# Per-pair copy of the value slices moved from GpSimd to SBUF-to-SBUF DMAs issued by the sync engine, with the orderings that GpSimd's waits carried restated on the tensor engine

A Trainium2 kernel in raw Bass, reviewed for correctness before it was run.

## The reference

~~~python
import numpy as np
import jax
import jax.numpy as jnp
def _softmax(x, axis=-1):
    return jax.nn.softmax(x, axis=axis)
def _gelu(x):
    return jax.nn.gelu(x, approximate=True)
def _silu(x):
    return jax.nn.silu(x)
def _sigmoid(x):
    return jax.nn.sigmoid(x)
def _layernorm(x, axis=-1, eps=1e-05):
    m = jnp.mean(x, axis=axis, keepdims=True)
    v = jnp.var(x, axis=axis, keepdims=True)
    return (x - m) / jnp.sqrt(v + eps)
def _scatter_add(tgt, idx, src, axis=0):
    return tgt.at[idx].add(src)
def _segment_sum(src, seg, n):
    return jax.ops.segment_sum(src, seg, n)
kernel_name = 'mk_vit_tower_d1_tok_img1024_r4_af52ec'
def setup_inputs(seed: int=0):
    np.random.seed(seed)
    _w = jnp.asarray
    def _rec_inputs():
        import jax
        import jax.numpy as jnp
        _rk = jax.random.key(seed)
        x = -0.00016672 + 0.999947 * jax.random.normal(jax.random.fold_in(_rk, 1), (16, 3, 96, 96), jnp.float32)
        return x
    x = _rec_inputs()
    def _L0_tok_setup():
        import jax, jax.numpy as jnp
        import numpy as np
        IMG = 96
        PATCH = 16
        C_IN = 3
        EMBED = 256
        NPH = IMG // PATCH
        NUM_PATCHES = NPH * NPH
        PATCH_DIM = PATCH * PATCH * C_IN
        key = jax.random.key(seed)
        k_x, k_w, k_b, k_cls, k_pos = jax.random.split(key, 5)
        x = jax.random.normal(k_x, (64, C_IN, IMG, IMG), dtype=jnp.float32)
        W = jax.random.normal(k_w, (EMBED, PATCH_DIM), dtype=jnp.float32) * (1.0 / np.sqrt(PATCH_DIM))
        b = jax.random.normal(k_b, (EMBED,), dtype=jnp.float32) * 0.01
        cls_token = jax.random.normal(k_cls, (1, 1, EMBED), dtype=jnp.float32) * 0.02
        pos_embed = jax.random.normal(k_pos, (1, NUM_PATCHES + 1, EMBED), dtype=jnp.float32) * 0.02
        return {'x': x, 'W': W, 'b': b, 'cls_token': cls_token, 'pos_embed': pos_embed}
    _L0_tok_all = _L0_tok_setup()
    _L0_tok_in = {k: v for k, v in _L0_tok_all.items() if k in ('W', 'b', 'cls_token', 'pos_embed')}
    del _L0_tok_all
    def _L0_attn_setup():
        import jax, jax.numpy as jnp
        import numpy as np
        B, S, D = (2, 512, 256)
        H, DH = (16, 64)
        N_CTX = 512
        IGNORE = -100000.0
        key = jax.random.key(seed)
        ks = jax.random.split(key, 6)
        scale = 0.02
        return {'x': jax.random.normal(ks[0], (B, S, D), dtype=jnp.float32), 'W_Q': jax.random.normal(ks[1], (H, DH, D), dtype=jnp.float32) * scale, 'W_K': jax.random.normal(ks[2], (H, DH, D), dtype=jnp.float32) * scale, 'W_V': jax.random.normal(ks[3], (H, DH, D), dtype=jnp.float32) * scale, 'W_O': jax.random.normal(ks[4], (H, D, DH), dtype=jnp.float32) * scale, 'b_Q': jnp.zeros((H, DH), dtype=jnp.float32), 'b_K': jnp.zeros((H, DH), dtype=jnp.float32), 'b_V': jnp.zeros((H, DH), dtype=jnp.float32), 'b_O': jnp.zeros((D,), dtype=jnp.float32)}
    _L0_attn_all = _L0_attn_setup()
    _L0_attn_in = {k: v for k, v in _L0_attn_all.items() if k in ('W_Q', 'W_K', 'W_V', 'W_O', 'b_Q', 'b_K', 'b_V', 'b_O')}
    del _L0_attn_all
    def _L0_ffn_setup():
        import jax, jax.numpy as jnp
        import numpy as np
        EPS = 1e-05
        def _quantize(W):
            gamma = jnp.mean(jnp.abs(W))
            return jnp.clip(jnp.round(W / (gamma + EPS)), -1.0, 1.0)
        key = jax.random.key(seed)
        k_x, k_w1, k_b1, k_w2, k_b2 = jax.random.split(key, 5)
        n_embd = 256
        d_ff = 4 * n_embd
        B, S = (4, 1024)
        bound1 = 1.0 / np.sqrt(n_embd)
        bound2 = 1.0 / np.sqrt(d_ff)
        x = jax.random.normal(k_x, (B, S, n_embd), dtype=jnp.float32)
        W1 = jax.random.uniform(k_w1, (d_ff, n_embd), jnp.float32, -bound1, bound1)
        b1 = jax.random.uniform(k_b1, (d_ff,), jnp.float32, -bound1, bound1)
        W2 = jax.random.uniform(k_w2, (n_embd, d_ff), jnp.float32, -bound2, bound2)
        b2 = jax.random.uniform(k_b2, (n_embd,), jnp.float32, -bound2, bound2)
        return {'x': x, 'W1': W1, 'b1': b1, 'W2': W2, 'b2': b2}
    _L0_ffn_all = _L0_ffn_setup()
    _L0_ffn_in = {k: v for k, v in _L0_ffn_all.items() if k in ('W1', 'b1', 'W2', 'b2')}
    del _L0_ffn_all
    return {'x': x, 'L0_tok_W': _L0_tok_in['W'], 'L0_tok_b': _L0_tok_in['b'], 'L0_tok_cls_token': _L0_tok_in['cls_token'], 'L0_tok_pos_embed': _L0_tok_in['pos_embed'], 'L0_attn_W_Q': _L0_attn_in['W_Q'], 'L0_attn_W_K': _L0_attn_in['W_K'], 'L0_attn_W_V': _L0_attn_in['W_V'], 'L0_attn_W_O': _L0_attn_in['W_O'], 'L0_attn_b_Q': _L0_attn_in['b_Q'], 'L0_attn_b_K': _L0_attn_in['b_K'], 'L0_attn_b_V': _L0_attn_in['b_V'], 'L0_attn_b_O': _L0_attn_in['b_O'], 'L0_ffn_W1': _L0_ffn_in['W1'], 'L0_ffn_b1': _L0_ffn_in['b1'], 'L0_ffn_W2': _L0_ffn_in['W2'], 'L0_ffn_b2': _L0_ffn_in['b2']}
def reference(x, L0_tok_W, L0_tok_b, L0_tok_cls_token, L0_tok_pos_embed, L0_attn_W_Q, L0_attn_W_K, L0_attn_W_V, L0_attn_W_O, L0_attn_b_Q, L0_attn_b_K, L0_attn_b_V, L0_attn_b_O, L0_ffn_W1, L0_ffn_b1, L0_ffn_W2, L0_ffn_b2):
    import jax
    import jax.numpy as jnp
    def _L0_tok_ref(x, W, b, cls_token, pos_embed):
        import jax, jax.numpy as jnp
        import numpy as np
        IMG = 96
        PATCH = 16
        C_IN = 3
        EMBED = 256
        NPH = IMG // PATCH
        NUM_PATCHES = NPH * NPH
        PATCH_DIM = PATCH * PATCH * C_IN
        B, C, H, Wd = x.shape
        nph, npw = (H // PATCH, Wd // PATCH)
        patches = x.reshape(B, C, nph, PATCH, npw, PATCH)
        patches = patches.transpose(0, 2, 4, 1, 3, 5)
        patches = patches.reshape(B, nph * npw, C * PATCH * PATCH)
        proj = jnp.einsum('bnd,ed->bne', patches, W) + b
        cls = jnp.broadcast_to(cls_token, (B, 1, cls_token.shape[-1]))
        out = jnp.concatenate([cls, proj], axis=1) + pos_embed
        return out
    def _L0_attn_ref(x, W_Q, W_K, W_V, W_O, b_Q, b_K, b_V, b_O):
        import jax, jax.numpy as jnp
        import numpy as np
        B, S, D = (2, 512, 256)
        H, DH = (16, 64)
        N_CTX = 512
        IGNORE = -100000.0
        attn_scale = jnp.sqrt(jnp.asarray(DH, dtype=x.dtype))
        q = jnp.einsum('ihm,bpm->bpih', W_Q, x) + b_Q
        k = jnp.einsum('ihm,bpm->bpih', W_K, x) + b_K
        v = jnp.einsum('ihm,bpm->bpih', W_V, x) + b_V
        attn_scores = jnp.einsum('bpih,bqih->bipq', q, k) / attn_scale
        qs, ks_ = (attn_scores.shape[-2], attn_scores.shape[-1])
        mask = jnp.tril(jnp.ones((qs, ks_), dtype=bool))
        attn_scores = jnp.where(mask, attn_scores, jnp.asarray(IGNORE, dtype=attn_scores.dtype))
        attn_matrix = jax.nn.softmax(attn_scores, axis=-1)
        z = jnp.einsum('bpih,biqp->bqih', v, attn_matrix)
        out = jnp.einsum('idh,bqih->bqd', W_O, z) + b_O
        return out
    def _L0_ffn_ref(x, W1, b1, W2, b2):
        import jax, jax.numpy as jnp
        import numpy as np
        EPS = 1e-05
        def _quantize(W):
            gamma = jnp.mean(jnp.abs(W))
            return jnp.clip(jnp.round(W / (gamma + EPS)), -1.0, 1.0)
        Wq1 = _quantize(W1)
        Wq2 = _quantize(W2)
        h = jax.nn.relu(jnp.einsum('bsd,fd->bsf', x, Wq1) + b1)
        out = jnp.einsum('bsf,df->bsd', h, Wq2) + b2
        return out
    h = _L0_tok_ref(x, L0_tok_W, L0_tok_b, L0_tok_cls_token, L0_tok_pos_embed)
    h = h + _L0_attn_ref(_layernorm(h, axis=-1), L0_attn_W_Q, L0_attn_W_K, L0_attn_W_V, L0_attn_W_O, L0_attn_b_Q, L0_attn_b_K, L0_attn_b_V, L0_attn_b_O)
    h = h + _L0_ffn_ref(_layernorm(h, axis=-1), L0_ffn_W1, L0_ffn_b1, L0_ffn_W2, L0_ffn_b2)
    return h
_drawn_inputs = setup_inputs
def setup_inputs(seed=0):
    import zlib
    import numpy as np
    out = dict(_drawn_inputs(seed))
    spreads = {'L0_attn_b_Q': (0.0, 0.8),
     'L0_attn_b_K': (0.0, 2.0),
     'L0_attn_b_V': (0.0, 0.1),
     'L0_attn_b_O': (0.0, 0.1)}
    factors = {'L0_tok_b': 5.327,
     'L0_attn_W_Q': 8.0,
     'L0_attn_W_K': 8.0,
     'L0_ffn_b1': 21.545,
     'L0_ffn_b2': 64.0}
    for name, (base, spread) in spreads.items():
        noise = np.random.default_rng([zlib.crc32(name.encode()), seed]).standard_normal(out[name].shape)
        drawn = base * np.exp(spread * noise) if base else spread * noise
        out[name] = jnp.asarray(drawn.astype(out[name].dtype))
    for name, factor in factors.items():
        out[name] = (out[name] * factor).astype(out[name].dtype)
    return out
~~~

## The kernel before

This version passed the check below.

Parts that the change does not touch are left out, as marked.

~~~python
import concourse.bass as bass
from concourse import mybir
from contextlib import ExitStack
from itertools import zip_longest
F32 = mybir.dt.float32
F32R = mybir.dt.float32r
ALU = mybir.AluOpType
ACT = mybir.ActivationFunctionType
AX = mybir.AxisListType
IMAGES, SEQ, DIM = 16, 37, 256
TOKENS = IMAGES * SEQ
PATCH_DIM = 3 * 16 * 16
KP = PATCH_DIM // 128
KD = DIM // 128
HEADS, HEAD_DIM = 16, 64
PAIRS = HEADS // 2
FF = 1024
FT = FF // 128
TILES = [(t, min(128, TOKENS - t)) for t in range(0, TOKENS, 128)]
NT = len(TILES)
PER_GROUP = 128 // SEQ
GROUP = PER_GROUP * SEQ
GROUPS = [(g, min(GROUP, TOKENS - g)) for g in range(0, TOKENS, GROUP)]
NG = len(GROUPS)
UNITS = 2 * NG
UW = GROUP + 1
HALF = TOKENS // 2
ZHALF = [(0, 3 * GROUP), (3 * GROUP, TOKENS)]
FFN_CHUNKS = [(0, 256, 0, 2), (256, TOKENS, 2, NT)]
PASSES_AT = [(3, 2), (2, 2), (2, 2), (2, 2), (2, 2), (1, 2), (0, 0)]
VALUES_AT = 3
SPLIT_AT = (1, 2)
EARLY = 4
QUERIES_AT, KEYS_AT = (1, 3), (4, 5)
EPS = 1e-5
SCALE = float(HEAD_DIM) ** -0.5
HIDDEN_KEY = -1e5 / SCALE
OTHER_IMAGE = -1e30
def vit_block(nc, xw, wqk, wv, wo, w1, w2, bias_cols, bias_rows, tok_bias, cls, pos, out):
    with ExitStack() as ctx:
        def sb(name, shape, dt=F32):
            return ctx.enter_context(nc.sbuf_tensor(name, shape, dt))
        def overlay(*specs):
# ... lines 44 to 50 left out
            for i, spec in enumerate(specs):
                if i != held:
                    with nc.sbuf_tensor(*spec) as tensors[i]:
                        pass
            tensors[held] = sb(*specs[held])
            return [tensors[i] for i in range(len(specs))]
        def sem(name):
            return ctx.enter_context(nc.semaphore(name))
        XW = [128, KP, TOKENS + DIM]
        xw_sb, attn = overlay(("xw_sb", XW, F32), ("attn", [128, 3 * UNITS * UW], F32))
        xw_hi, z_hi = overlay(("xw_hi", XW, F32R), ("z_hi", [128, PAIRS * TOKENS], F32R))
        xw_lo, V, h_lo = overlay(("xw_lo", XW, F32R), ("V", [128, NG, FF], F32), ("h_lo", [128, FT, TOKENS], F32R))
        wqk_sb, h_hi = overlay(("wqk_sb", [128, (PAIRS + 1) * KD * 256], F32), ("h_hi", [128, FT, TOKENS], F32R))
        wv_sb = sb("wv_sb", [128, KD, FF])
# ... lines 65 to 92 left out
        XC = GROUP * NG
        xn_hi, xn_lo = sb("xn_hi", [128, KD, XC], F32R), sb("xn_lo", [128, KD, XC], F32R)
        V = V[0:GROUP, :, :]
        Vp = [sb(f"Vp{n}", [GROUP, NG, 128]) for n in range(2)]
        HR = max(b - a for a, b, _, _ in FFN_CHUNKS)
        qk, late = overlay(("qk", [128, 4 * TOKENS], F32), ("late", [128, 2 * HR + NT * DIM], F32))
        QT = [qk[:, n * TOKENS:(n + 1) * TOKENS] for n in (0, 1)]
        KT = [qk[:, n * TOKENS:(n + 1) * TOKENS] for n in (2, 3)]
# ... lines 101 to 103 left out
        P = [by_unit[:, 0], by_unit[:, 1]]
        SM = by_unit[:, 2]
# ... lines 106 to 108 left out
        PT = [pt[:, n * 2 * UW:(n + 1) * 2 * UW].rearrange("p (h q) -> p h q", h=2) for n in range(2)]
        B = [ctx.enter_context(nc.psum_tensor(f"bank{n}", [128, 512], F32)) for n in range(8)]
        S_BANK, T_BANK, Z_BANK, J_BANK = B[0:2], B[2:4], B[4:6], B[6:8]
        XT_BANK = [B[6:8], [B[3], B[5]]]
        O_BANK = [B[6], B[7], B[0], B[1], B[2]]
        U_BANK = [B[4], B[6], B[7]]
        D_BANK = [B[0], B[1], B[2], B[3], B[5]]
# ... lines 116 to 133 left out
        wqh_done, wq_ready = sem("wqh_done"), sem("wq_ready")
        abs_done, total_done, gam_done, gate_done, gate_ready = (
            sem(n) for n in ("abs_done", "total_done", "gam_done", "gate_done", "gate_ready"))
        below_done, wff_ready = sem("below_done"), sem("wff_ready")
        v_done = sem("v_done")
        va_ready, vd_ready = sem("va_ready"), sem("vd_ready")
        vp_ready = sem("vp_ready")
        proj_done = sem("proj_done")
        q_ready, k_ready = sem("q_ready"), sem("k_ready")
        s_done, sm_ready, exp_done = sem("s_done"), sem("sm_ready"), sem("exp_done")
        inv_ready, p_ready = sem("inv_ready"), sem("p_ready")
        t_done = sem("t_done")
        pt_ready = [sem("pt_even_ready"), sem("pt_odd_ready")]
        z_done, z_ready = [sem("z0_done"), sem("z1_done")], [sem("z0_ready"), sem("z1_ready")]
        zh_done = [sem("zh0_done"), sem("zh1_done")]
        hb0_ready, hb1_ready = sem("hb0_ready"), sem("hb1_ready")
        o_done = sem("o_done")
        f1_done, relu_done, hh_done, ff_ready = sem("f1_done"), sem("relu_done"), sem("hh_done"), sem("ff_ready")
        f2_done, y_ready, stored = sem("f2_done"), sem("y_ready"), sem("stored")
        block = ctx.enter_context(nc.Block())
        def cols_of(group_units, j):
            return cols[:, bass.ds(group_units * 8 + j, 1)]
        def steps(eng, step):
            step(0, 0)
            with eng.Fori(0, PAIRS // 2 - 1) as twice:
                step(twice * 2 + 1, 1)
                step(twice * 2 + 2, 0)
            step(PAIRS - 1, 1)
            step(PAIRS, 0)
        def count(eng, value):
            if not isinstance(value, int):
                eng.lower_val(value)
            return value
        def has(j, lo, hi):
            return lo <= j < hi if isinstance(j, int) else True
        @block.sync
        def _(sp):
            for k in range(KP):
                sp.dma_start(xw_sb[:, k, :], xw[k]).then_inc(ld_xw[k], 16)
            sp.dma_start(pos_sb[:, :], pos).then_inc(ld_small, 16)
            sp.dma_start(first_sb[0:1, :], cls).then_inc(ld_small, 16)
            sp.dma_start(first_sb[1:SEQ, :], tok_bias.broadcast_to([SEQ - 1, DIM])).then_inc(ld_small, 16)
            sp.dma_start(wv_sb[:, :, :], wv).then_inc(ld_wv, 16)
            sp.dma_start(cols[:, :], bias_cols).then_inc(ld_cols, 16)
            sp.dma_start(rows[:, :], bias_rows.broadcast_to([128, 2 * DIM])).then_inc(ld_rows, 16)
            sp.dma_start(w1_sb[:, :], w1).then_inc(ld_w1, 16)
            sp.dma_start(w2_sb[:, :], w2).then_inc(ld_w2, 16)
            sp.dma_start(wqk_sb[:, 0:PAIRS * KD * 256], wqk).then_inc(ld_wqk, 16)
            sp.dma_start(wo_sb[:, :], wo).then_inc(ld_wo, 16)
            for i, (t, n) in enumerate(TILES):
                sp.wait_ge(y_ready, i + 1)
                sp.dma_start(out[t:t + n, :], y[0:n, i, :]).then_inc(stored, 16)
            sp.wait_ge(stored, 16 * NT)
        @block.gpsimd
        def _(pool):
            pool.memset(onehot[:, :].bitcast(F32), 0.0).then_inc(filled, 1)
            pool.memset(ident[:, :], 0.0).then_inc(filled, 1)
            pool.memset(mask[:, :], 0.0).then_inc(filled, 1)
            pool.memset(power[:, :], -0.5).then_inc(filled, 1)
            pool.wait_ge(filled, 4)
            pool.affine_select(out=onehot[:, :], in_=onehot[:, :].bitcast(F32), compare_op=ALU.not_equal, fill=1.0, base=0,
                               pattern=[[0, IMAGES], [-1, SEQ]], channel_multiplier=1).then_inc(consts_ready, 1)
            pool.affine_select(out=ident[:, :], in_=ident[:, :], compare_op=ALU.not_equal, fill=1.0, base=0,
                               pattern=[[-1, 128]], channel_multiplier=1).then_inc(consts_ready, 1)
            mk = mask[:, 0:GROUP]
            pool.affine_select(out=mk, in_=mk, compare_op=ALU.is_ge, fill=HIDDEN_KEY, base=0,
                               pattern=[[-1, GROUP]], channel_multiplier=1).then_inc(filled, 1)
            pool.wait_ge(filled, 5)
            pool.affine_select(out=mk, in_=mk, compare_op=ALU.is_ge, fill=OTHER_IMAGE, base=0,
                               pattern=[[-SEQ, PER_GROUP], [0, SEQ]], channel_multiplier=1).then_inc(filled, 1)
            pool.wait_ge(filled, 6)
            pool.affine_select(out=mk, in_=mk, compare_op=ALU.is_ge, fill=OTHER_IMAGE, base=SEQ - 1,
                               pattern=[[SEQ, PER_GROUP], [0, SEQ]], channel_multiplier=-1).then_inc(consts_ready, 1)
            def inverse_root(i, rs):
                pool.wait_ge(ve_ready, i + 1)
                t = i % NT
                n = TILES[t][1]
                pool.tensor_tensor(rs[0:n, t:t + 1], ve[0:n, t:t + 1], power[0:n, :], ALU.pow).then_inc(pow_done, 1)
            for i in range(NT):
                inverse_root(i, rs0)
            pool.wait_ge(ld_rows, 16)
            for i, (t, n) in enumerate(TILES):
                pool.wait_ge(h_ready, i + 1)
                pool.wait_ge(xn_done, i + 1)
                pool.tensor_tensor(h0[0:n, i, :], h0[0:n, i, :], rows[0:n, 0:DIM], ALU.add).then_inc(hb0_ready, 1)
            pool.wait_ge(wff_ready, 2)
            pool.wait_ge(woh_done, 1)
            pool.tensor_tensor(wo_lo[:, :], wo_sb[:, :], wo_hi[:, :].bitcast(F32),
                               ALU.subtract).then_inc(wo_ready, 1)
            def step(j, par):
                if has(j, 0, PAIRS):
                    if isinstance(j, int) and j == 0:
                        pool.wait_ge(va_ready, NG)
                        pool.wait_ge(vd_ready, NG)
                    if has(j, 2, PAIRS):
                        pool.wait_ge(z_ready[1], j)
                    pool.tensor_copy(Vp[par][:, :, :], V[:, :, bass.ds(j * 128, 128)]).then_inc(vp_ready, 1)
                    for half, units, n in ((0, slice(0, 6), GROUP), (1, slice(6, 10), GROUP), (1, slice(10, 12), SEQ)):
                        pool.wait_ge(inv_ready, 2 * j + half + 1)
                        pool.wait_ge(exp_done, 12 * j + units.stop)
                        p = P[par][0:n, units, 0:n]
                        pool.tensor_tensor(p, p, rinv[0:n, units].unsqueeze(2).broadcast_to(list(p.shape)),
                                           ALU.mult).then_inc(p_ready, 1)
            steps(pool, step)
            for i, (t, n) in enumerate(TILES):
                inverse_root(NT + i, rs1)
            for i, (t, n) in enumerate(TILES):
                pool.wait_ge(h_ready, NT + i + 1)
                pool.wait_ge(xn_done, NT + i + 1)
                pool.tensor_tensor(h1[0:n, i, :], h1[0:n, i, :], rows[0:n, DIM:2 * DIM], ALU.add).then_inc(hb1_ready, 1)
        def transposed_hi(act, i):
            t, n = TILES[i % NT]
            act.wait_ge(xt_done, i + 1)
            bank = XT_BANK[i // NT][i % 2]
            act.activation(xn_hi[:, :, t:t + n], bank[:, 0:2 * 128].rearrange("p (k t) -> p k t", k=2)[:, :, 0:n],
                           ACT.Copy, scale=-0.5).then_inc(xh_done, 1)
        def relus(act, c, f0, f1):
            t0, t1, _, _ = FFN_CHUNKS[c]
            for f in range(f0, f1):
                act.wait_ge(f1_done, c * FT + f + 1)
                if c * FT + f >= 2:
                    act.wait_ge(ff_ready, c * FT + f - 1)
                act.activation(hr[f % 2][:, 0:t1 - t0], U_BANK[(c * FT + f) % 3][:, 0:t1 - t0], ACT.Relu,
                               bias=cols[:, 24 + f:25 + f]).then_inc(relu_done, 1)
        @block.scalar
        def _(act):
            for k in range(KP):
                act.wait_ge(ld_xw[k], 16)
                act.activation(xw_hi[:, k, :], xw_sb[:, k, :], ACT.Copy).then_inc(xwh_done, 1)
            act.wait_ge(ld_wv, 16)
            for k in range(KD):
                act.activation(wv_hi[:, k, :], wv_sb[:, k, :], ACT.Copy).then_inc(wvh_done, 1)
            for i, (t, n) in enumerate(TILES):
                act.wait_ge(stat_done, i + 1)
                act.activation(h0[0:n, i, :], B[i][0:n, 0:DIM], ACT.Copy).then_inc(h_ready, 1)
                if i >= 2:
                    transposed_hi(act, i - 2)
            for m in range(2):
                act.wait_ge((ld_w1, ld_w2)[m], 16)
                if m:
                    act.wait_ge(abs_done, m)
                else:
                    act.wait_ge(wv_ready, KD)
                act.activation(below, (w1_sb, w2_sb)[m][:, :], ACT.Abs,
                               accum_out=absum[:, m:m + 1]).then_inc(abs_done, 1)
            def values_a(g):
                act.wait_ge(v_done, 2 * g + 1)
                act.activation(V[:, g, 0:512], B[(2 * g) % 4][0:GROUP, :], ACT.Copy).then_inc(va_ready, 1)
            for g in range(NG - 1):
                if g < 2:
                    transposed_hi(act, NT - 2 + g)
                values_a(g)
            def queries(j, par, c):
                n = count(act, 4 * j + c + 1)
                act.wait_ge(ld_cols, 16)
                act.wait_ge(proj_done, n)
                act.activation(QT[par][:, c * HALF:(c + 1) * HALF], J_BANK[c][:, 0:HALF], ACT.Identity,
                               bias=cols_of(0, j)).then_inc(q_ready, 1)
            queries(0, 0, 0)
# ... lines 293 to 296 left out
            def attended_hi(j, half):
                a, b = ZHALF[half]
                n = count(act, j + 1)
                act.wait_ge(ld_cols, 16)
                act.wait_ge(z_done[half], n)
                act.activation(z_hi[:, bass.ds(j * TOKENS + a, b - a)], Z_BANK[half][:, 0:b - a], ACT.Identity,
                               bias=cols_of(2, j)).then_inc(zh_done[half], 1)
            def step(j, par):
                for g, (t, n) in enumerate(GROUPS):
                    if has(j, 1, PAIRS + 1) and g % 2:
                        act.wait_ge(t_done, 6 * (j - 1) + g + 1)
                        act.activation(PT[1][0:n, :, 0:n],
                                       T_BANK[1][0:n, 0:2 * UW].rearrange("p (h q) -> p h q", h=2)[:, :, 0:n],
                                       ACT.Copy).then_inc(pt_ready[1], 1)
                    if g in QUERIES_AT and has(j, 0, PAIRS - 1):
                        queries(j + 1, 1 - par, QUERIES_AT.index(g))
                    if has(j, 0, PAIRS):
                        for h in range(2):
                            u = 2 * g + h
                            act.wait_ge(sm_ready, 12 * j + u + 1)
                            act.activation(P[par][0:n, u, 0:n], SM[0:n, u, 0:n], ACT.Exp, bias=nmax[0:n, u:u + 1],
                                           scale=-1.0, accum_out=rsum[0:n, u:u + 1]).then_inc(exp_done, 1)
                    if isinstance(j, int) and j == 0 and g == VALUES_AT:
                        values_a(NG - 1)
                    if g == 4 and has(j, 1, PAIRS + 1):
                        attended_hi(j - 1, 0)
                if has(j, 1, PAIRS + 1):
                    attended_hi(j - 1, 1)
            steps(act, step)
            for i in range(NT - 2):
                transposed_hi(act, NT + i)
# ... lines 328 to 343 left out
        def _(dve):
# ... lines 345 to 349 left out
            dve.memset(rsum[:, :], 1.0).then_inc(zeros_ready, 1)
            for n, free in enumerate((*pt_ready, *z_ready)):
                dve.memset(rinv[:, n:n + 1], 1.0).then_inc(free, 1)
            for k in range(KP):
# ... lines 354 to 367 left out
            def variance(i, src):
                t = i % NT
                n = TILES[t][1]
                dve.wait_ge(emb_done if i < NT else h_ready, i + 1)
                dve.bn_stats(stat[0:n, t, :], src).then_inc(stat_done, 1)
                yield
# ... lines 374 to 379 left out
            def normalise(i, h, rs, rt):
# ... lines 381 to 390 left out
                if i < NT:
                    dve.wait_ge(h_ready, i + 1)
                else:
                    dve.wait_ge(xt_done, i - NT + 1)
                dve.tensor_scalar(xn[0:n, t, :], h[0:n, t, :], mv[0:n, t, 0:1], w,
                                  ALU.subtract, ALU.mult).then_inc(xn_done, 1)
                yield
            def together(*chains):
                for parts in zip_longest(*chains):
                    pass
            def transposed_lo(i):
                t, n = TILES[i % NT]
                dve.wait_ge(xh_done, i + 1)
                src = XT_BANK[i // NT][i % 2][:, 0:2 * 128].rearrange("p (k t) -> p k t", k=2)[:, :, 0:n]
                dve.scalar_tensor_tensor(xn_lo[:, :, t:t + n], src, -0.5, xn_hi[:, :, t:t + n].bitcast(F32),
                                         ALU.mult, ALU.subtract).then_inc(xn_ready, 1)
            def split_pair(j, par):
                src = wqk_sb[:, bass.ds(j * (KD * 256), KD * 256)]
                dve.tensor_copy(wqk_hi[par][:, :], src).then_inc(wqh_done, 1)
                yield
                dve.wait_ge(wqh_done, j + 1)
                dve.tensor_tensor(wqk_lo[par][:, :], src, wqk_hi[par][:, :].bitcast(F32),
                                  ALU.subtract).then_inc(wq_ready, 1)
                yield
            for i in range(NT + 1):
                together(*([variance(i, B[i][0:TILES[i][1], 0:DIM])] if i < NT else []),
                         *([normalise(i - 1, h0, rs0, rt0)] if i else []))
                if 2 <= i < NT:
                    transposed_lo(i - 2)
            def ternary(m):
                src, dst = ((w1_sb, w1q), (w2_sb, w2q))[m]
                if m == 0:
                    dve.wait_ge(abs_done, 2)
                else:
                    dve.wait_ge(wff_ready, 1)
                dve.tensor_scalar(below, src[:, :], gate[:, 2 + m:3 + m], None, ALU.is_lt).then_inc(below_done, 1)
# ... lines 427 to 429 left out
            def values_b(g):
                dve.wait_ge(v_done, 2 * g + 2)
                dve.tensor_copy(V[:, g, 512:1024], B[(2 * g + 1) % 4][0:GROUP, :]).then_inc(vd_ready, 1)
            for g in range(NG - 1):
                if g < 2:
                    transposed_lo(NT - 2 + g)
# ... lines 436 to 439 left out
                if g == 1:
                    dve.wait_ge(total_done, 1)
                    dve.tensor_scalar(gate[:, 0:2], Z_BANK[0][:, 0:2], 1.0 / (DIM * FF), EPS,
                                      ALU.mult, ALU.add).then_inc(gam_done, 1)
                    dve.wait_ge(gam_done, 1)
                    dve.tensor_scalar(gate[:, 2:4], gate[:, 0:2], -0.5, None, ALU.mult).then_inc(gate_done, 1)
                    dve.wait_ge(gate_done, 1)
                    dve.tensor_scalar(gate[:, 0:2], gate[:, 0:2], 0.5, None, ALU.mult).then_inc(gate_ready, 1)
                    dve.wait_ge(gate_ready, 1)
                if g in (1, 2):
                    ternary(g - 1)
            def keys(j, par, c):
                dve.wait_ge(proj_done, 4 * j + c + 3)
                if isinstance(j, int) and j == 0 and c == 0:
                    dve.wait_ge(ld_cols, 16)
                dve.tensor_scalar(KT[par][:, c * HALF:(c + 1) * HALF], J_BANK[c][:, 0:HALF],
                                  cols_of(1, j), None, ALU.add).then_inc(k_ready, 1)
            keys(0, 0, 0)
            keys(0, 0, 1)
            def inverse_sums(j, half):
                u = slice(6 * half, 6 * half + 6)
                dve.wait_ge(exp_done, 12 * j + 6 * half + 6)
                if has(j, 1, PAIRS):
                    dve.wait_ge(p_ready, 3 * j - 2 + 2 * half)
                dve.reciprocal(rinv[:, u], rsum[:, u]).then_inc(inv_ready, 1)
            def masked_scores(j, g):
                t, n = GROUPS[g]
                for h in range(2):
                    u = 2 * g + h
                    if has(j, 1, PAIRS):
                        dve.wait_ge(exp_done, 12 * (j - 1) + u + 1)
                    n_done = count(dve, 12 * j + u + 1)
                    dve.wait_ge(consts_ready, 3)
                    dve.wait_ge(s_done, n_done)
# ... lines 474 to 477 left out
            def even_transposed(j, g):
                n = GROUPS[g][1]
                dve.wait_ge(t_done, 6 * j + g + 1)
                dve.tensor_copy(PT[0][0:n, :, 0:n],
                                T_BANK[0][0:n, 0:2 * UW].rearrange("p (h q) -> p h q", h=2)[:, :, 0:n]
                                ).then_inc(pt_ready[0], 1)
            def step(j, par):
                split = iter(())
                for g in range(NG):
                    if g in (2, 4) and has(j, 1, PAIRS + 1):
                        even_transposed(j - 1, g)
                    if has(j, 0, PAIRS):
                        masked_scores(j, g)
                    if g == SPLIT_AT[0] and has(j, 0, PAIRS - 1):
                        dve.wait_ge(proj_done, 4 * (j + 1))
                        if has(j, 0, PAIRS - 2):
                            split = split_pair(j + 2, par)
                    if g in SPLIT_AT:
                        next(split, None)
                    if g in KEYS_AT and has(j, 0, PAIRS - 1):
                        keys(j + 1, 1 - par, KEYS_AT.index(g))
                    if g == 4 and has(j, 1, PAIRS + 1):
                        attended_lo(j - 1, 0)
                    if g == 3 and has(j, 0, PAIRS):
                        inverse_sums(j, 0)
                    if g == VALUES_AT and isinstance(j, int) and j == 0:
                        values_b(NG - 1)
                if has(j, 0, PAIRS):
                    inverse_sums(j, 1)
                    even_transposed(j, 0)
                if has(j, 1, PAIRS + 1):
                    attended_lo(j - 1, 1)
            def attended_lo(j, half):
                a, b = ZHALF[half]
                at = bass.ds(j * TOKENS + a, b - a)
                n = count(dve, j + 1)
                dve.wait_ge(ld_cols, 16)
                dve.wait_ge(zh_done[half], n)
                dve.scalar_tensor_tensor(z_lo[:, at], Z_BANK[half][:, 0:b - a], cols_of(2, j), z_hi[:, at].bitcast(F32),
                                         ALU.add, ALU.subtract).then_inc(z_ready[half], 1)
            steps(dve, step)
            def residual(i):
                t, n = TILES[i]
# ... lines 521 to 539 left out
        def _(pe):
            mm = nc.tensor.matmul
            def finish(passes):
                for _ in passes:
                    pass
            def embed(i, k):
                t, n = TILES[i]
                for m, (a, b) in enumerate(((xw_hi, xw_hi), (xw_hi, xw_lo), (xw_lo, xw_hi))):
                    mm(B[i][0:n, 0:DIM], a[:, k, t:t + n], b[:, k, TOKENS:], start=(k == 0 and m == 0), stop=False)
            def transposes(i):
                t, n = TILES[i % NT]
# ... lines 551 to 558 left out
            def values(g):
                for half in range(2):
                    if 2 * g + half >= 4:
                        pe.wait_ge((va_ready, vd_ready)[half], g - 1)
                    c = slice(half * 512, half * 512 + 512)
                    terms = [(k, a, b) for k in range(KD) for a, b in ((xn_hi, wv_hi), (xn_hi, wv_lo), (xn_lo, wv_hi))]
# ... lines 565 to 588 left out
            pe.wait_ge(h_ready, NT)
            for g in range(NG - 1):
                pe.wait_ge(xn_ready, min(NT, g + 1))
                finish(values(g))
                if g < 2:
                    transposes(NT - 2 + g)
                if g == 1:
                    pe.wait_ge(abs_done, 2)
                    mm(Z_BANK[0][:, 0:2], ones[:, :], absum[:, :], start=True, stop=True).then_inc(total_done, 1)
            def projection(j, par):
                for c in range(4):
                    what, half = c // 2, c % 2
                    if c == 0:
                        pe.wait_ge(wq_ready, j + 1)
                    if what:
                        pe.wait_ge(q_ready, 2 * j + half + 1)
                    elif has(j, 1, PAIRS):
                        pe.wait_ge(k_ready, 2 * j + half - 1)
                    tok = slice(half * HALF, (half + 1) * HALF)
                    terms = [(k, a, b) for k in range(KD) for a, b in
                             ((wqk_hi[par], xn_hi), (wqk_hi[par], xn_lo), (wqk_lo[par], xn_hi))]
                    for m, (k, a, b) in enumerate(terms):
                        w = slice(k * 256 + what * 128, k * 256 + what * 128 + 128)
                        last = mm(J_BANK[half][:, 0:HALF], a[:, w], b[:, k, tok],
                                  start=(m == 0), stop=(m == len(terms) - 1))
                        if m == len(terms) - 1:
                            last.then_inc(proj_done, 1)
                        yield
            finish(projection(0, 0))
            def scores(j, par, g):
                t, n = GROUPS[g]
                if g == 0:
                    pe.wait_ge(q_ready, 2 * j + 2)
                    pe.wait_ge(k_ready, 2 * j + 2)
                for h in range(2):
                    if g >= 1 or has(j, 1, PAIRS):
                        read = count(pe, 12 * j + 2 * g + h - 1)
                        if g == NG - 1:
                            pe.wait_ge(ld_cols, 16)
                        pe.wait_ge(sm_ready, read)
                    elif h == 0:
                        pe.wait_ge(va_ready, NG - 1)
                        pe.wait_ge(vd_ready, NG - 1)
                    d = slice(64 * h, 64 * h + 64)
                    mm(S_BANK[h][0:n, 0:n], QT[par][d, t:t + n], KT[par][d, t:t + n],
                       start=True, stop=True).then_inc(s_done, 1)
            def probs_transposed(j, par, g):
                t, n = GROUPS[g]
                divided = count(pe, 3 * j + (1, 1, 1, 2, 2, 3)[g])
                read = count(pe, 3 * j + g // 2 + 1)
                pe.wait_ge(consts_ready, 2)
                if g in (0, 3, 5):
                    pe.wait_ge(p_ready, divided)
                if g >= 2 or has(j, 1, PAIRS):
                    pe.wait_ge(pt_ready[g % 2], read)
                for h in range(2):
                    last = nc.tensor.transpose(T_BANK[g % 2][0:n, h * UW:h * UW + n], P[par][0:n, 2 * g + h, 0:n],
                                               ident[0:n, 0:n])
                last.then_inc(t_done, 1)
            def attend(j, par, g):
                t, n = GROUPS[g]
                half, at = g // 3, t - ZHALF[g // 3][0]
                if g == 0:
                    pe.wait_ge(vp_ready, j + 1)
                if g == 0 and isinstance(j, int) and j == 0:
                    pe.wait_ge(gam_done, 1)
                if g % 3 == 0 and has(j, 1, PAIRS):
                    pe.wait_ge(z_ready[half], j + 1)
                here = count(pe, 3 * j + g // 2 + 2)
                if g == NG - 1:
                    pe.wait_ge(ld_cols, 16)
                pe.wait_ge(pt_ready[g % 2], here)
                for h in range(2):
                    last = mm(Z_BANK[half][64 * h:64 * h + 64, at:at + n], Vp[par][0:n, g, 64 * h:64 * h + 64],
                              PT[g % 2][0:n, h, 0:n], start=True, stop=True)
                if g % 3 == 2:
                    last.then_inc(z_done[half], 1)
            def output(i, pairs):
                t, n = TILES[i]
                for j in pairs:
                    if j == 0:
                        pe.wait_ge(wo_ready, 1)
                        if i == 0:
                            pe.wait_ge(k_ready, 2 * PAIRS)
                        if i == 2:
                            pe.wait_ge(sm_ready, UNITS * PAIRS)
                        if i == 4:
                            pe.wait_ge(pt_ready[0], 3 * PAIRS + 1)
                    pe.wait_ge(z_ready[0], j + 2)
                    if t + n > ZHALF[0][1]:
                        pe.wait_ge(z_ready[1], j + 2)
                    tok, w = slice(j * TOKENS + t, j * TOKENS + t + n), slice(j * DIM, (j + 1) * DIM)
                    for m, (a, b) in enumerate(((z_hi, wo_hi), (z_hi, wo_lo), (z_lo, wo_hi))):
                        last = mm(O_BANK[i][0:n, 0:DIM], a[:, tok], b[:, w],
                                  start=(j == 0 and m == 0), stop=(j == PAIRS - 1 and m == 2))
                        if j == PAIRS - 1 and m == 2:
                            last.then_inc(o_done, 1)
                        yield
            def step(j, par):
                last_values = values(NG - 1) if isinstance(j, int) and j == 0 else iter(())
                if has(j, 0, PAIRS - 1):
                    passes = projection(j + 1, 1 - par)
                elif j == PAIRS - 1:
                    passes = (p for i in range(2) for p in output(i, range(PAIRS - 3)))
                else:
                    passes = (p for i, pairs in ((0, range(PAIRS - 3, PAIRS - 1)), (1, range(PAIRS - 3, PAIRS - 1)),
                                                 (2, range(PAIRS - 1))) for p in output(i, pairs))
                for g in range(NG + 1):
                    for _ in range(PASSES_AT[g][0]):
                        next(passes, None)
                    if g < NG and has(j, 1, PAIRS + 1):
                        probs_transposed(j - 1, 1 - par, g)
                    if not has(j, 0, PAIRS):
                        for _ in range(3):
                            next(passes, None)
                    if g >= 1 and has(j, 1, PAIRS + 1):
                        attend(j - 1, 1 - par, g - 1)
                    if g < NG and has(j, 0, PAIRS):
                        scores(j, par, g)
                    for _ in range(4):
                        next(last_values, None)
                    for _ in range(PASSES_AT[g][1]):
                        next(passes, None)
                if not has(j, 0, PAIRS - 1):
                    for _ in passes:
                        pass
            steps(pe, step)
            def up(c, f):
                t0, t1, _, i1 = FFN_CHUNKS[c]
                n = c * FT + f
                if f == 0:
                    pe.wait_ge(xn_ready, NT + i1)
                if n >= 3:
                    pe.wait_ge(relu_done, n - 2)
                terms = [(k, b) for k in range(KD) for b in (xn_hi, xn_lo)]
                for m, (k, b) in enumerate(terms):
                    last = mm(U_BANK[n % 3][:, 0:t1 - t0], w1q[:, k * FF + f * 128:k * FF + f * 128 + 128], b[:, k, t0:t1],
                              start=(m == 0), stop=(m == len(terms) - 1))
                last.then_inc(f1_done, 1)
            def down(i):
                t, n = TILES[i]
                pe.wait_ge(ff_ready, FT if i < FFN_CHUNKS[0][3] else 2 * FT)
                if i < 3:
                    pe.wait_ge(h_ready, NT + 3 + i)
                for f in range(FT):
                    for m, a in enumerate((h_hi, h_lo)):
                        last = mm(D_BANK[i][0:n, 0:DIM], a[:, f, t:t + n], w2q[:, f * DIM:(f + 1) * DIM],
                                  start=(f == 0 and m == 0), stop=(f == FT - 1 and m == 1))
                        if f == FT - 1 and m == 1:
                            last.then_inc(f2_done, 1)
                        yield
            finish(output(0, range(PAIRS - 1, PAIRS)))
            finish(output(1, range(PAIRS - 1, PAIRS)))
            finish(output(2, range(PAIRS - 1, PAIRS)))
            pe.wait_ge(pt_ready[1], 3 * PAIRS + 1)
            transposes(NT)
            finish(output(3, range(PAIRS)))
            transposes(NT + 1)
            finish(output(4, range(PAIRS)))
            transposes(NT + 2)
            pe.wait_ge(wff_ready, 2)
            for f in range(FT):
                up(0, f)
                if f % 4 == 3:
                    transposes(NT + 3 + f // 4)
            downs = (p for i in range(FFN_CHUNKS[0][3]) for p in down(i))
            for f in range(FT):
                up(1, f)
                for _ in range(7 if f >= 3 else 0):
                    next(downs, None)
            finish(downs)
            for i in range(FFN_CHUNKS[0][3], NT):
                finish(down(i))
def kernel(**inputs):
    import numpy as np
# ... lines 764 to 790 left out
    args = [nc.dram_tensor(f"in_{n}", a.shape, mybir.dt.from_np(a.dtype), kind="ExternalInput").ap()
            for n, a in arrays.items()]
    out = nc.dram_tensor("out", (TOKENS, DIM), F32, kind="ExternalOutput").ap()
# ... lines 794 to 797 left out
~~~

## The change

The GpSimd engine spends part of every head pair copying the pair's 128 value columns into `Vp`, ahead of the softmax division that the tensor engine waits for. The change gives that copy to DMAs issued by the otherwise idle sync engine, in the same `steps` loop, with `vp_ready` now counted in sixteens. GpSimd's old waits for the last value group also protected PSUM banks that the transposes reuse, so the tensor engine now waits for `va_ready`, `vd_ready` and `gam_done` itself at the end of pair 0.

~~~diff
--- before.py
+++ after.py
@@ -179,8 +179,19 @@
             sp.dma_start(w1_sb[:, :], w1).then_inc(ld_w1, 16)
             sp.dma_start(w2_sb[:, :], w2).then_inc(ld_w2, 16)
             sp.dma_start(wqk_sb[:, 0:PAIRS * KD * 256], wqk).then_inc(ld_wqk, 16)
             sp.dma_start(wo_sb[:, :], wo).then_inc(ld_wo, 16)
+            def step(j, par):
+                if has(j, 0, PAIRS):
+                    read, copied = count(sp, j), count(sp, 16 * j)
+                    sp.wait_ge(va_ready, NG)
+                    if has(j, 1, PAIRS):
+                        sp.wait_ge(z_ready[1], read)
+                        sp.wait_ge(vp_ready, copied)
+                    else:
+                        sp.wait_ge(vd_ready, NG)
+                    sp.dma_start(Vp[par][:, :, :], V[:, :, bass.ds(j * 128, 128)]).then_inc(vp_ready, 16)
+            steps(sp, step)
             for i, (t, n) in enumerate(TILES):
                 sp.wait_ge(y_ready, i + 1)
                 sp.dma_start(out[t:t + n, :], y[0:n, i, :]).then_inc(stored, 16)
             sp.wait_ge(stored, 16 * NT)
@@ -221,14 +232,8 @@
             pool.tensor_tensor(wo_lo[:, :], wo_sb[:, :], wo_hi[:, :].bitcast(F32),
                                ALU.subtract).then_inc(wo_ready, 1)
             def step(j, par):
                 if has(j, 0, PAIRS):
-                    if isinstance(j, int) and j == 0:
-                        pool.wait_ge(va_ready, NG)
-                        pool.wait_ge(vd_ready, NG)
-                    if has(j, 2, PAIRS):
-                        pool.wait_ge(z_ready[1], j)
-                    pool.tensor_copy(Vp[par][:, :, :], V[:, :, bass.ds(j * 128, 128)]).then_inc(vp_ready, 1)
                     for half, units, n in ((0, slice(0, 6), GROUP), (1, slice(6, 10), GROUP), (1, slice(10, 12), SEQ)):
                         pool.wait_ge(inv_ready, 2 * j + half + 1)
                         pool.wait_ge(exp_done, 12 * j + units.stop)
                         p = P[par][0:n, units, 0:n]
@@ -648,11 +653,9 @@
             def attend(j, par, g):
                 t, n = GROUPS[g]
                 half, at = g // 3, t - ZHALF[g // 3][0]
                 if g == 0:
-                    pe.wait_ge(vp_ready, j + 1)
-                if g == 0 and isinstance(j, int) and j == 0:
-                    pe.wait_ge(gam_done, 1)
+                    pe.wait_ge(vp_ready, 16 * (j + 1))
                 if g % 3 == 0 and has(j, 1, PAIRS):
                     pe.wait_ge(z_ready[half], j + 1)
                 here = count(pe, 3 * j + g // 2 + 2)
                 if g == NG - 1:
@@ -709,10 +712,13 @@
                         next(last_values, None)
                     for _ in range(PASSES_AT[g][1]):
                         next(passes, None)
                 if not has(j, 0, PAIRS - 1):
-                    for _ in passes:
-                        pass
+                    finish(passes)
+                if isinstance(j, int) and j == 0:
+                    pe.wait_ge(va_ready, NG)
+                    pe.wait_ge(vd_ready, NG)
+                    pe.wait_ge(gam_done, 1)
             steps(pe, step)
             def up(c, f):
                 t0, t1, _, i1 = FFN_CHUNKS[c]
                 n = c * FT + f
~~~

## The check

The check is the build for the chip, then a run in the instruction-level simulator with its race detector on. The run must end, and the outputs must be finite and agree with the reference within bounds. The ways it can end:

A. it passes
B. a data race: two accesses to the same memory (SBUF, PSUM or DRAM) that nothing orders, a PSUM bank conflict among them
C. a semaphore race: a wait that different increments can meet, or an increment or clear that is not ordered with a wait and can change what the wait sees
D. deadlock or hang: instructions wait on each other for ever, whether the build finds the cycle, the simulator stops, or the run times out
E. NaN or inf turns up in an output or on the way
F. wrong values: finite, but they differ from the reference by more than the check allows
G. a read of memory that was never written or still holds another tile's data, or an access out of bounds
H. the build refuses the kernel: no space, an operand or instruction that the hardware rules do not allow, or a check of the builder such as low-precision accumulation
I. the chip stops the program with an error

## The review, before the run

Sizes: GROUP = 111, NG = 6, PAIRS = 8. The loop covers j = 1..6, and j = 0, 7 and 8 are unrolled. At j = 8 `has(j, 0, PAIRS)` is false, so the sync engine issues exactly eight copies and `vp_ready` ends at 128.

**Semaphore `vp_ready`.** The Trainium skill's page "DMA: Bandwidth & Descriptors" says that only the full sixteen means the data landed, and that two DMAs in flight on one semaphore can satisfy a wait early. Here copy j is issued after `sp.wait_ge(vp_ready, copied)` with copied = 16j, so only one is in flight. `pe.wait_ge(vp_ready, 16 * (j + 1))` can be met only once copy j is complete. No GpSimd increment of 1 is left in the shown code.

**Reads of `V`.** Copy 0 waits for `va_ready` and `vd_ready` at NG, so both halves of all six groups are written. Later copies follow on the same sequencer. `V` shares bytes with `h_lo`. The last copy reaches 128 before `attend(7)`, which precedes every `up` matmul and thus every ReLU and `h_lo` write.

**Reuse of `Vp[par]`.** Copy j overwrites what `attend(j-2)` read. `z_ready[1]` starts at 1 from the `rinv` memset, and `attended_lo(j-2, 1)` raises it to j, so `sp.wait_ge(z_ready[1], read)` with read = j is exact. At j = 1 the other buffer is fresh and the value 1 suffices.

**Orderings lost with GpSimd's waits.** This place deserves the least trust.
- `values(5)` writes B[2] and B[3], which are also `T_BANK`. The first transpose was formerly held until ACT and DVE had read them, through `p_ready`. The new waits for `va_ready` and `vd_ready` at NG stand at the end of pair 0, and `probs_transposed(0)` first runs in step 1.
- `gam_done` protects `Z_BANK[0]`, first rewritten by `attend(0)` in step 1. The earlier wait covers it.
- GpSimd no longer waits for `z_ready[1]` before dividing `P[par]`. ACT's exps at step j follow its step j-1 wait at g = 5 for `t_done` = 6(j-2)+6, so all transposes of pair j-2 have read `P[par]`. GpSimd then waits for `exp_done`.
- `rinv` is still kept by `inv_ready` one way and `p_ready` 3j-2+2·half the other.

**Deadlock.** The new tensor-engine wait needs `values_a(5)` and `values_b(5)`, both in step 0 at g = 3. They need `v_done` 11 and 12. `values(5)` has 12 passes, issued four per g, so they are out by g = 2. The 24 projection passes for pair 1 and all scores of pair 0 also precede the wait. Nothing ACT or DVE needs before g = 3 comes from step 1. Copy j needs `attended_lo(j-2, 1)`, which belongs to step j-1, while `attend(j)` is in step j+1, so there is no cycle. The sync engine issues all loads before blocking, and its stores come after the copies.

**Shapes and build.** Source and destination are both [111, 6, 128] fp32 with no cast, partitions come from dim 0, and runs are 512 bytes. Offsets reach at most 7·128 + 128 = 1024. 111 partitions confine the copy to few DMA engines, which costs speed only. The residual doubt is a loop-dependent SBUF source offset in a DMA; the shown code has no earlier example of one, though the same slice expression built for GpSimd. The loop helper runs per engine.

**Uninitialised data and numerics.** The old copy read the same full 111 rows of group 5. A copy is exact, so results do not change. `finish(passes)` equals the loop it replaces.

A 81%, B 6%, C 3%, D 2%, E 0%, F 1%, G 1%, H 6%, I 0%.

Forecast: A

## The result

The version passed the check.

## An earlier try

An earlier version of this change failed with a data race:

~~~text
PsumBankConflict: PSUM bank conflict (core 0): PE WRITE(bank2) and the earlier Activation READ(bank2) both use PSUM bank 2, partitions 0-31, and nothing orders them: the earlier instruction is Activation instruction #39 and engine PE is only synchronized with Activation instructions through #36. Two engines may not access one 2048-byte PSUM bank within the same 32-partition quadrant at the same time, reads included and whether or not their bytes overlap (here partitions 0-110 on Activation and 0-110 on PE): the bank is one single-ported RAM per partition and the hardware does not arbitrate. On trn2 the NEFF runs to completion and NRT reports TRAINIUM_NC_ERROR_TYPE_PSUM_COLLISION (NRT_EXEC_COMPLETED_WITH_ERR, code 1004), a colliding read can return corrupted data and a colliding Activation or DVE write is mostly dropped; measured for every pairing of a PE write, an Activation read or write and a DVE read or write in one block, clean across quadrants and across banks. Order the two with a semaphore wait, or put them on different banks. (neuron-cc's scheduler fences such pairs, in a pass concourse does not run; Tile serializes the accesses to each PSUM bank.)
[cut]
~~~

From that version to this one:

~~~diff
--- before.py
+++ after.py
@@ -176,24 +176,25 @@
             sp.dma_start(wv_sb[:, :, :], wv).then_inc(ld_wv, 16)
             sp.dma_start(cols[:, :], bias_cols).then_inc(ld_cols, 16)
             sp.dma_start(rows[:, :], bias_rows.broadcast_to([128, 2 * DIM])).then_inc(ld_rows, 16)
             sp.dma_start(w1_sb[:, :], w1).then_inc(ld_w1, 16)
             sp.dma_start(w2_sb[:, :], w2).then_inc(ld_w2, 16)
             sp.dma_start(wqk_sb[:, 0:PAIRS * KD * 256], wqk).then_inc(ld_wqk, 16)
             sp.dma_start(wo_sb[:, :], wo).then_inc(ld_wo, 16)
             def step(j, par):
                 if has(j, 0, PAIRS):
-                    if isinstance(j, int) and j == 0:
-                        sp.wait_ge(va_ready, NG)
+                    read, copied = count(sp, j), count(sp, 16 * j)
+                    sp.wait_ge(va_ready, NG)
+                    if has(j, 1, PAIRS):
+                        sp.wait_ge(z_ready[1], read)
+                        sp.wait_ge(vp_ready, copied)
+                    else:
                         sp.wait_ge(vd_ready, NG)
-                    else:
-                        sp.wait_ge(z_ready[1], j)
-                        sp.wait_ge(vp_ready, 16 * j)
                     sp.dma_start(Vp[par][:, :, :], V[:, :, bass.ds(j * 128, 128)]).then_inc(vp_ready, 16)
             steps(sp, step)
             for i, (t, n) in enumerate(TILES):
                 sp.wait_ge(y_ready, i + 1)
                 sp.dma_start(out[t:t + n, :], y[0:n, i, :]).then_inc(stored, 16)
             sp.wait_ge(stored, 16 * NT)
         @block.gpsimd
         def _(pool):
             pool.memset(onehot[:, :].bitcast(F32), 0.0).then_inc(filled, 1)
@@ -648,20 +649,18 @@
                 for h in range(2):
                     last = nc.tensor.transpose(T_BANK[g % 2][0:n, h * UW:h * UW + n], P[par][0:n, 2 * g + h, 0:n],
                                                ident[0:n, 0:n])
                 last.then_inc(t_done, 1)
             def attend(j, par, g):
                 t, n = GROUPS[g]
                 half, at = g // 3, t - ZHALF[g // 3][0]
                 if g == 0:
                     pe.wait_ge(vp_ready, 16 * (j + 1))
-                if g == 0 and isinstance(j, int) and j == 0:
-                    pe.wait_ge(gam_done, 1)
                 if g % 3 == 0 and has(j, 1, PAIRS):
                     pe.wait_ge(z_ready[half], j + 1)
                 here = count(pe, 3 * j + g // 2 + 2)
                 if g == NG - 1:
                     pe.wait_ge(ld_cols, 16)
                 pe.wait_ge(pt_ready[g % 2], here)
                 for h in range(2):
                     last = mm(Z_BANK[half][64 * h:64 * h + 64, at:at + n], Vp[par][0:n, g, 64 * h:64 * h + 64],
                               PT[g % 2][0:n, h, 0:n], start=True, stop=True)
@@ -708,20 +707,23 @@
                     if g >= 1 and has(j, 1, PAIRS + 1):
                         attend(j - 1, 1 - par, g - 1)
                     if g < NG and has(j, 0, PAIRS):
                         scores(j, par, g)
                     for _ in range(4):
                         next(last_values, None)
                     for _ in range(PASSES_AT[g][1]):
                         next(passes, None)
                 if not has(j, 0, PAIRS - 1):
-                    for _ in passes:
-                        pass
+                    finish(passes)
+                if isinstance(j, int) and j == 0:
+                    pe.wait_ge(va_ready, NG)
+                    pe.wait_ge(vd_ready, NG)
+                    pe.wait_ge(gam_done, 1)
             steps(pe, step)
             def up(c, f):
                 t0, t1, _, i1 = FFN_CHUNKS[c]
                 n = c * FT + f
                 if f == 0:
                     pe.wait_ge(xn_ready, NT + i1)
                 if n >= 3:
                     pe.wait_ge(relu_done, n - 2)
                 terms = [(k, b) for k in range(KD) for b in (xn_hi, xn_lo)]
~~~

## Which parts matter

Each of these was run through the same check:

- the change without its part at lines 183 to 183 (from `for i, (t, n) in enumerate(TILES):`) of the kernel before: deadlocked ("DeadlockException: Deadlock detected! / simulate(): machine quiescent with 9 timeline(s) still parked — deadlock: /   core 0 I-1808: parked on SemWait { wait: SyncWait { sync_type: semaphore, id: 150, ant_name: Some("vp_ready"), wait_mode: sem_ge_reg, wait_value: None, wait_reg: Some("PE_tmp_1805") }, receive_overhead_ns: 12 }")
- the change without its part at lines 225 to 230 (from `if isinstance(j, int) and j == 0:`) of the kernel before: failed with a data race ("RaceCondition: Single-core race (core 0) / WRITE(Vp0) without proper synchronization with prior op WRITE(Vp0) that updates vp_ready to 16, but this WRITE only waited on vp_ready >= 0. The prior op is SDMA packets on HWDGE queue of SP (qSPDynamicHW) engines 0,1,2 (#16 on engine 0). / Prior Instruction I-70 :  SP DMACopy wait:S[vd_ready]>=6 out=[dt.float32@Vp0_set:[[768, 111], [128, 6], [1, 128]]] in=[dt.float32@V_set:[[6144, 111], [1024, 6], [1, 128]]] queue=qSPDynamicHW mode=Copy oob_is_err=True cce_op=AluOpType.bypass single_packet=False ant_dge_precook")
- the change without its part at lines 652 to 654 (from `pe.wait_ge(vp_ready, j + 1)`) of the kernel before: failed with a semaphore race ("SemaphoreRace: PE (I-1850) waits for semaphore $150 vp_ready >= 1, which can be met part-way through SP (I-70) (incremented it to 16): on hardware the wait may pass before all of it has landed.")

## Why

**Bank 2, where the earlier try failed.** `B[(2 * g) % 4]` at g = 5 is B[2], so `values_a(5)` on ACT reads the bank that is also `T_BANK[0]`. In the kernel before, GpSimd waited for `va_ready` and `vd_ready` at NG ahead of its first division. The transposes' wait on `p_ready` therefore carried both.

Without that wait, the first division needs `exp_done` 6. The exps of groups 0 to 2 precede `values_a(NG - 1)` in ACT's step 0, so `p_ready` no longer says that B[2] was read. The earlier try moved the waits to the sync engine and gave the tensor engine none. It stopped on a PE write of bank 2 against an Activation read, ACT #39, with PE synchronised through #36.

The gap of three fits the code. At g = 3, ACT runs `queries(1, ..)`, two exps and then `values_a(5)`. PE knows of that query copy because `projection(1)` waits for `q_ready` 4. Part of ACT's list is left out, so the numbers alone do not prove the match. The new `pe.wait_ge(va_ready, NG)` at the end of step 0 precedes the first `probs_transposed`, in step 1.

**No deadlock from that wait.** Ahead of it, PE has issued all 12 passes of `values(5)`, all 24 of `projection(1)` and every score of pair 0. `values_a(5)` and `values_b(5)`, both at g = 3 of step 0, need nothing later.

**`vp_ready` in sixteens.** The Trainium skill's "DMA: Bandwidth & Descriptors" says that a hardware-generated DMA on k engines has the other 16 − k increments written at once. The tool names engines 0,1,2 for a 111-partition copy, so k = 3 and the count can stand at 13 before any data lands. With the old `pe.wait_ge(vp_ready, j + 1)` the check reported a semaphore race. `16 * (j + 1)` needs the whole copy.

That value would still be ambiguous with two copies in flight. `sp.wait_ge(vp_ready, copied)`, with copied = 16j, keeps one in flight. Dropping this wait alone was not run.

**One writer of `Vp`.** With GpSimd's copy left in beside the DMA, the check found two unordered writes of `Vp0`. With the sync engine's loop left out, nothing increments `vp_ready`; PE parked on it and the run deadlocked.

**Reuse of `Vp[par]`.** `z_ready[1]` starts at 1 and is j after `attended_lo(j-2, 1)`. That follows `z_done[1]`, set by the last matmul of `attend(j-2)`. `sp.wait_ge(z_ready[1], read)` with read = j is exact; one less would let copy j overwrite a slice still being read (not run).

**`P[par]` without GpSimd's `z_ready[1]` wait.** In step j-1 at g = 5, ACT waits for `t_done` 6(j-2)+6, so the exps of pair j come after every transpose of pair j-2. GpSimd then waits for `exp_done`.

**Not settled.** The three PE waits were never tried apart. From the code, `vd_ready` looks already covered: `projection(2)` waits for `k_ready` 3, and `keys(1, .., 0)` follows `values_b(5)` on DVE. `gam_done` also looks covered by DVE's program order. The old `gam_done` wait in `attend` seems never to have been emitted: `attend` gets j - 1, which for pair 0 is a loop expression, so `isinstance(j, int)` is false. Nor does any run show why the sync engine repeats its `va_ready` wait on each trip.

## On a chip

The pass shows ordering and values, not speed: the tool message places a `Vp` copy on three DMA engines, and nothing shown says whether it beats the GpSimd copy in time. It also leaves open how a DMA whose SBUF source offset depends on the loop behaves on a chip; nothing shown measures that.

## The review in hindsight

The forecast was right. The step that decided it was the list "Orderings lost with GpSimd's waits": it named `values(5)` in B[2] and B[3], their reuse as `T_BANK`, the old path through `p_ready`, and the new waits ahead of step 1. The earlier try failed on that path, at bank 2. The `vp_ready` step was also sound, and the semaphore race with `j + 1` bears it out.

Two things were thin. The review did not separate the wait that carries the load, `va_ready`, from those that look redundant. On `gam_done` it did not see that the old guarded wait in `attend` seems never to have been emitted for pair 0. The remaining doubt about a loop-dependent SBUF source in a DMA was closed by the pass for the build and the simulator, not for a chip.

## What to carry to other kernels

When work moves off an engine, list every wait that engine made and ask which later increments carried those waits to others; a PSUM bank may have been protected only through such a chain, and that order then has to reach the engine that next accesses the bank through some other wait. When a copy becomes a DMA, change every wait on its semaphore to the full multiple of sixteen, since smaller values can be met before the data lands. Remove the old writer in the same change, and where a wait counts only the earlier DMAs on a semaphore, as `16 * (j + 1)` does here, issue no later one on it until those have landed.
